# Earlier activation transposes in the ternary FFN pipeline, and a new order of memory recall and transposes in the second attention's PSUM ring

A Trainium2 kernel in raw Bass, reviewed for correctness before it was run.

## The reference

~~~python
import numpy as np
import jax
import jax.numpy as jnp
def _softmax(x, axis=-1):
    return jax.nn.softmax(x, axis=axis)
def _gelu(x):
    return jax.nn.gelu(x, approximate=True)
def _silu(x):
    return jax.nn.silu(x)
def _sigmoid(x):
    return jax.nn.sigmoid(x)
def _layernorm(x, axis=-1, eps=1e-05):
    m = jnp.mean(x, axis=axis, keepdims=True)
    v = jnp.var(x, axis=axis, keepdims=True)
    return (x - m) / jnp.sqrt(v + eps)
def _scatter_add(tgt, idx, src, axis=0):
    return tgt.at[idx].add(src)
def _segment_sum(src, seg, n):
    return jax.ops.segment_sum(src, seg, n)
kernel_name = 'mk_macaron_d2_jaxref_r4_c1d1af'
def setup_inputs(seed: int=0):
    np.random.seed(seed)
    _w = jnp.asarray
    def _L0_attn_setup():
        import jax, jax.numpy as jnp
        import numpy as np
        B, L, D, H = (4, 1024, 256, 16)
        HD = D // H
        SCALE = 1.0 / np.sqrt(HD)
        key = jax.random.key(seed)
        ks = jax.random.split(key, 6)
        x = jax.random.normal(ks[0], (B, L, D), dtype=jnp.float32)
        Wqkv_w = jax.random.normal(ks[1], (3 * D, D), dtype=jnp.float32) * (1.0 / np.sqrt(D))
        Wqkv_b = jax.random.normal(ks[2], (3 * D,), dtype=jnp.float32) * 0.02
        out_w = jax.random.normal(ks[3], (D, D), dtype=jnp.float32) * (1.0 / np.sqrt(D))
        out_b = jax.random.normal(ks[4], (D,), dtype=jnp.float32) * 0.02
        gamma_raw = jax.random.uniform(ks[5], (H,), dtype=jnp.float32, minval=0.0, maxval=2.0)
        return {'x': x, 'Wqkv_w': Wqkv_w, 'Wqkv_b': Wqkv_b, 'out_w': out_w, 'out_b': out_b, 'gamma_raw': gamma_raw}
    _L0_attn_in = _L0_attn_setup()
    def _L0_ffn_setup():
        import jax, jax.numpy as jnp
        import numpy as np
        BLOCK = 16
        _GRID = jnp.array([0.0, 0.5, 1.0, 1.5, 2.0, 3.0, 4.0, 6.0], dtype=jnp.float32)
        _MID = jnp.array([0.25, 0.75, 1.25, 1.75, 2.5, 3.5, 5.0], dtype=jnp.float32)
        def fp4_quant_dequant(x):
            shape = x.shape
            xb = x.reshape(shape[:-1] + (shape[-1] // BLOCK, BLOCK))
            scale = jnp.max(jnp.abs(xb), axis=-1, keepdims=True) / 6.0
            scale = jnp.maximum(scale, jnp.float32(1e-12))
            xn = xb / scale
            idx = jnp.searchsorted(_MID, jnp.abs(xn))
            q = _GRID[idx] * jnp.sign(xn) * scale
            return q.reshape(shape)
        def fp4_linear(x, w):
            xq = fp4_quant_dequant(x)
            wq = fp4_quant_dequant(w)
            return jnp.einsum('bsk,nk->bsn', xq, wq)
        key = jax.random.key(seed)
        k1, k2, k3, k4 = jax.random.split(key, 4)
        H, I = (256, 704)
        x = jax.random.normal(k1, (4, 1024, H), dtype=jnp.float32)
        w_gate = jax.random.normal(k2, (I, H), dtype=jnp.float32) * 0.02
        w_up = jax.random.normal(k3, (I, H), dtype=jnp.float32) * 0.02
        w_down = jax.random.normal(k4, (H, I), dtype=jnp.float32) * 0.02
        return {'x': x, 'w_gate': w_gate, 'w_up': w_up, 'w_down': w_down}
    _L0_ffn_in = _L0_ffn_setup()
    def _L1_attn_setup():
        import jax, jax.numpy as jnp
        import numpy as np
        EPS = 1e-06
        def elu1(x):
            return jax.nn.elu(x) + 1.0
        key = jax.random.key(seed)
        ks = jax.random.split(key, 8)
        B, S, H, NH, M = (1, 512, 256, 16, 4)
        D = H // NH
        scale = 1.0 / np.sqrt(H)
        return {'hidden_states': jax.random.normal(ks[0], (B, S, H), jnp.float32), 'w_q': jax.random.normal(ks[1], (H, H), jnp.float32) * scale, 'w_k': jax.random.normal(ks[2], (H, H), jnp.float32) * scale, 'w_v': jax.random.normal(ks[3], (H, H), jnp.float32) * scale, 'w_o': jax.random.normal(ks[4], (H, H), jnp.float32) * scale, 'gate': jax.random.normal(ks[5], (NH,), jnp.float32), 'memories': jax.random.uniform(ks[6], (M, NH, D, D), jnp.float32), 'memory_norms': jax.random.uniform(ks[7], (M, NH, D), jnp.float32)}
    _L1_attn_in = _L1_attn_setup()
    def _L1_ffn_setup():
        import jax, jax.numpy as jnp
        import numpy as np
        EMB = 256
        FF = 4 * EMB
        def _ternary(w):
            scale = jnp.maximum(jnp.mean(jnp.abs(w)), 1e-08)
            w_t = jnp.clip(jnp.round(w / scale), -1.0, 1.0)
            return w + jax.lax.stop_gradient(w_t - w)
        key = jax.random.key(seed)
        kx, k1, k2, kb1, kb2 = jax.random.split(key, 5)
        x = jax.random.normal(kx, (4, 512, EMB), dtype=jnp.float32)
        lim1 = 1.0 / np.sqrt(EMB)
        lim2 = 1.0 / np.sqrt(FF)
        W1 = jax.random.uniform(k1, (FF, EMB), jnp.float32, -lim1, lim1)
        b1 = jax.random.uniform(kb1, (FF,), jnp.float32, -lim1, lim1)
        W2 = jax.random.uniform(k2, (EMB, FF), jnp.float32, -lim2, lim2)
        b2 = jax.random.uniform(kb2, (EMB,), jnp.float32, -lim2, lim2)
        return {'x': x, 'W1': W1, 'b1': b1, 'W2': W2, 'b2': b2}
    _L1_ffn_in = _L1_ffn_setup()
    _d = {'L0_attn_x': _L0_attn_in['x'], 'L0_attn_Wqkv_w': _L0_attn_in['Wqkv_w'], 'L0_attn_Wqkv_b': _L0_attn_in['Wqkv_b'], 'L0_attn_out_w': _L0_attn_in['out_w'], 'L0_attn_out_b': _L0_attn_in['out_b'], 'L0_attn_gamma_raw': _L0_attn_in['gamma_raw'], 'L0_ffn_w_gate': _L0_ffn_in['w_gate'], 'L0_ffn_w_up': _L0_ffn_in['w_up'], 'L0_ffn_w_down': _L0_ffn_in['w_down'], 'L1_attn_w_q': _L1_attn_in['w_q'], 'L1_attn_w_k': _L1_attn_in['w_k'], 'L1_attn_w_v': _L1_attn_in['w_v'], 'L1_attn_w_o': _L1_attn_in['w_o'], 'L1_attn_gate': _L1_attn_in['gate'], 'L1_attn_memories': _L1_attn_in['memories'], 'L1_attn_memory_norms': _L1_attn_in['memory_norms'], 'L1_ffn_W1': _L1_ffn_in['W1'], 'L1_ffn_b1': _L1_ffn_in['b1'], 'L1_ffn_W2': _L1_ffn_in['W2'], 'L1_ffn_b2': _L1_ffn_in['b2']}
    _x0 = _d['L0_attn_x']
    _d['L0_attn_x'] = jax.random.normal(jax.random.fold_in(jax.random.key(seed), 1), (8, 1024, 256), dtype=_x0.dtype)
    del _x0
    return _d
def reference(L0_attn_x, L0_attn_Wqkv_w, L0_attn_Wqkv_b, L0_attn_out_w, L0_attn_out_b, L0_attn_gamma_raw, L0_ffn_w_gate, L0_ffn_w_up, L0_ffn_w_down, L1_attn_w_q, L1_attn_w_k, L1_attn_w_v, L1_attn_w_o, L1_attn_gate, L1_attn_memories, L1_attn_memory_norms, L1_ffn_W1, L1_ffn_b1, L1_ffn_W2, L1_ffn_b2):
    def _L0_attn_ref(x, Wqkv_w, Wqkv_b, out_w, out_b, gamma_raw):
        import jax, jax.numpy as jnp
        import numpy as np
        B, L, D, H = (4, 1024, 256, 16)
        HD = D // H
        SCALE = 1.0 / np.sqrt(HD)
        b, l, dm = x.shape
        qkv = x @ Wqkv_w.T + Wqkv_b
        qkv = qkv.reshape(b, l, 3, H, HD).transpose(2, 0, 3, 1, 4)
        q, k, v = (qkv[0], qkv[1], qkv[2])
        k = k * SCALE
        g = jax.nn.sigmoid(gamma_raw)
        gb = g[None, :, None, None]
        qT = q.transpose(2, 0, 1, 3)
        kT = k.transpose(2, 0, 1, 3)
        vT = v.transpose(2, 0, 1, 3)
        def step(state, qkv_t):
            q_t, k_t, v_t = qkv_t
            state = gb * state + jnp.einsum('bhi,bhj->bhij', v_t, k_t)
            y_t = jnp.einsum('bhij,bhj->bhi', state, q_t)
            return (state, y_t)
        state0 = jnp.zeros((b, H, HD, HD), dtype=x.dtype)
        _, y = jax.lax.scan(step, state0, (qT, kT, vT))
        y = y.transpose(1, 0, 2, 3).reshape(b, l, dm)
        return y @ out_w.T + out_b
    def _L0_ffn_ref(x, w_gate, w_up, w_down):
        import jax, jax.numpy as jnp
        import numpy as np
        BLOCK = 16
        _GRID = jnp.array([0.0, 0.5, 1.0, 1.5, 2.0, 3.0, 4.0, 6.0], dtype=jnp.float32)
        _MID = jnp.array([0.25, 0.75, 1.25, 1.75, 2.5, 3.5, 5.0], dtype=jnp.float32)
        def fp4_quant_dequant(x):
            shape = x.shape
            xb = x.reshape(shape[:-1] + (shape[-1] // BLOCK, BLOCK))
            scale = jnp.max(jnp.abs(xb), axis=-1, keepdims=True) / 6.0
            scale = jnp.maximum(scale, jnp.float32(1e-12))
            xn = xb / scale
            idx = jnp.searchsorted(_MID, jnp.abs(xn))
            q = _GRID[idx] * jnp.sign(xn) * scale
            return q.reshape(shape)
        def fp4_linear(x, w):
            xq = fp4_quant_dequant(x)
            wq = fp4_quant_dequant(w)
            return jnp.einsum('bsk,nk->bsn', xq, wq)
        gate = fp4_linear(x, w_gate)
        y = fp4_linear(x, w_up)
        h = jax.nn.silu(gate) * y
        return fp4_linear(h, w_down)
    def _L1_attn_ref(hidden_states, w_q, w_k, w_v, w_o, gate, memories, memory_norms):
        import jax, jax.numpy as jnp
        import numpy as np
        EPS = 1e-06
        def elu1(x):
            return jax.nn.elu(x) + 1.0
        B, S, H = hidden_states.shape
        NH = gate.shape[0]
        D = H // NH
        def proj(w):
            return (hidden_states @ w.T).reshape(B, S, NH, D).transpose(0, 2, 1, 3)
        q, k, v = (proj(w_q), proj(w_k), proj(w_v))
        sq = elu1(q)
        sk = elu1(k)
        out_m = jnp.einsum('bhsd,mhde->mbhse', sq, memories)
        rel = jnp.einsum('bhsd,mhd->mbhs', sq, memory_norms)
        out_m = out_m / jnp.clip(rel, EPS, None)[..., None]
        weights = jax.nn.softmax(rel.mean(axis=-1), axis=0)
        mem_out = jnp.einsum('mbhse,mbh->bhse', out_m, weights)
        kv = jnp.einsum('bhsd,bhse->bhsde', sk, v)
        kv_cum = jnp.cumsum(kv, axis=2)
        k_cum = jnp.cumsum(sk, axis=2)
        num = jnp.einsum('bhsd,bhsde->bhse', sq, kv_cum)
        den = jnp.clip(jnp.einsum('bhsd,bhsd->bhs', sq, k_cum), EPS, None)
        local = num / den[..., None]
        g = jax.nn.sigmoid(gate)[None, :, None, None]
        out = g * mem_out + (1.0 - g) * local
        out = out.transpose(0, 2, 1, 3).reshape(B, S, H)
        return out @ w_o.T
    def _L1_ffn_ref(x, W1, b1, W2, b2):
        import jax, jax.numpy as jnp
        import numpy as np
        EMB = 256
        FF = 4 * EMB
        def _ternary(w):
            scale = jnp.maximum(jnp.mean(jnp.abs(w)), 1e-08)
            w_t = jnp.clip(jnp.round(w / scale), -1.0, 1.0)
            return w + jax.lax.stop_gradient(w_t - w)
        h = jnp.einsum('bsd,fd->bsf', x, _ternary(W1)) + b1
        h = jax.nn.gelu(h, approximate=False)
        out = jnp.einsum('bsf,df->bsd', h, _ternary(W2)) + b2
        return out
    x = L0_attn_x
    x = x + 0.5 * _L0_ffn_ref(_layernorm(x, axis=-1), L0_ffn_w_gate, L0_ffn_w_up, L0_ffn_w_down)
    x = x + _L0_attn_ref(_layernorm(x, axis=-1), L0_attn_Wqkv_w, L0_attn_Wqkv_b, L0_attn_out_w, L0_attn_out_b, L0_attn_gamma_raw)
    x = x + 0.5 * _L0_ffn_ref(_layernorm(x, axis=-1), L0_ffn_w_gate, L0_ffn_w_up, L0_ffn_w_down)
    x = x + 0.5 * _L1_ffn_ref(_layernorm(x, axis=-1), L1_ffn_W1, L1_ffn_b1, L1_ffn_W2, L1_ffn_b2)
    x = x + _L1_attn_ref(_layernorm(x, axis=-1), L1_attn_w_q, L1_attn_w_k, L1_attn_w_v, L1_attn_w_o, L1_attn_gate, L1_attn_memories, L1_attn_memory_norms)
    x = x + 0.5 * _L1_ffn_ref(_layernorm(x, axis=-1), L1_ffn_W1, L1_ffn_b1, L1_ffn_W2, L1_ffn_b2)
    return x
_drawn_inputs = setup_inputs
def setup_inputs(seed=0):
    import zlib
    import numpy as np
    out = dict(_drawn_inputs(seed))
    spreads = {}
    factors = {'L0_attn_out_b': 6.417,
     'L1_attn_w_q': 103.216,
     'L1_attn_w_k': 200.0,
     'L1_attn_w_v': 8.0,
     'L1_attn_w_o': 8.0,
     'L1_attn_gate': 8.0,
     'L1_attn_memories': 180.964,
     'L1_attn_memory_norms': 129.458,
     'L1_ffn_b1': 8.0,
     'L1_ffn_b2': 200.0,
     'L0_ffn_w_gate': 2.67}
    for name, (base, spread) in spreads.items():
        noise = np.random.default_rng([zlib.crc32(name.encode()), seed]).standard_normal(out[name].shape)
        drawn = base * np.exp(spread * noise) if base else spread * noise
        out[name] = jnp.asarray(drawn.astype(out[name].dtype))
    for name, factor in factors.items():
        out[name] = (out[name] * factor).astype(out[name].dtype)
    return out
~~~

## The kernel before

This version passed the check below.

Parts that the change does not touch are left out, as marked.

~~~python
from contextlib import ExitStack
import concourse.bass as bass
from concourse import mybir
P = 128
D = 256
NT = 64
NS = 16
NF = 704
NG = 2 * NF
FF = 1024
EPS_LN = 1e-5
EPS_A = 1e-6
MAGIC = 4194304.0
STEP = 1.5 * MAGIC
NUDGE = 1.0 - 2.0 ** -22
F32 = mybir.dt.float32
R32 = mybir.dt.float32r
ALU = mybir.AluOpType
ACT = mybir.ActivationFunctionType
AX = mybir.AxisListType.X
def macaron(nc, x, wgu, wd, wqkv, bqkv, bv, wo0, bo0, gam, w1, b1, w2, b2, aw, awo, gate, mem, mnorm, cst, out):
    pwd = nc.dram_tensor("pw_scratch", [16, 256], F32, kind="Internal").ap()
    top = ExitStack()
    with top:
        def sb(stack, name, shape, dt=F32):
            return stack.enter_context(nc.sbuf_tensor(name, shape, dt))
        def sem(name):
            return top.enter_context(nc.semaphore("s_" + name))
        PSA = top.enter_context(nc.psum_tensor("ps", [P, 4096], F32))
        PS = [PSA[:, 512 * i:512 * i + 512] for i in range(8)]
# ... lines 31 to 39 left out
        X = sb(top, "X", [P, NT, D])
# ... lines 41 to 51 left out
        XN = sb(top, "XN", [P, 4, D])
        XTH = [sb(top, f"XTH{i}", [P, 2, 512], R32) for i in range(2)]
        XTL = [sb(top, f"XTL{i}", [P, 2, 512], R32) for i in range(2)]
        xf = XN[:, :, :].rearrange("p j d -> p (j d)")
        lay0 = ExitStack()
        WGH = sb(lay0, "WGH", [P, 2, NG], R32)
        WGL = sb(lay0, "WGL", [P, 2, NG], R32)
        XV = sb(lay0, "fXV", [P, 4 * D])
# ... lines 60 to 63 left out
        SG = [sb(f0, f"fSG{i}", [P, NF]) for i in range(2)]
        H = [sb(f0, f"fH{i}", [P, NF]) for i in range(2)]
        V = [sb(f0, f"fV{i}", [P, NF]) for i in range(2)]
        HX = [sb(f0, f"fHX{i}", [P, NF]) for i in range(2)]
# ... lines 68 to 76 left out
        WDH = sb(lay0, "WDH", [P, 6, D], R32)
        WDL = sb(lay0, "WDL", [P, 6, D], R32)
# ... lines 79 to 83 left out
        HTH = [sb(turned_sb, f"fHTH{i}", [P, 6, P], R32) for i in range(2)]
        HTL = [sb(turned_sb, f"fHTL{i}", [P, 6, P], R32) for i in range(2)]
        HTF = sb(turned_sb, "fHTF", [P, 6, P])
        turned_sb.close()
        WN = sb(f0, "WN", [P, 11, D])
        WDN = sb(f0, "WDN", [P, 2, NF])
# ... lines 90 to 95 left out
        KM = [sb(lay0, "a0km0", [P, 2, 1024]), KMb]
        QP = [sb(lay0, "a0qp0", [P, 2, 512]), QPb]
# ... lines 98 to 107 left out
        DT = sb(lay0, "a0DT", [P, 2, 4, 64])
        KD = sb(lay0, "a0KD", [P, 16])
        GQ = sb(lay0, "a0GQ", [P, 2, 64])
        bdp = sb(lay0, "a0bdp", [P, 32])
        par25 = sb(lay0, "a0par", [P, 2])
        VP = [sb(lay0, f"a0vp{i}", [P, 2, D]) for i in range(2)]
        QT = [sb(lay0, "a0qt0", [P, 2, 512]), QTb]
        KT = [sb(lay0, "a0kt0", [P, 2, 512]), KTb]
# ... lines 116 to 122 left out
        SQ = [sb(a1, f"a1sq{i}", [P, 2, 512]) for i in range(4)]
        SK = sb(a1, "a1sk", [P, 2, 512])
# ... lines 125 to 127 left out
        NU = [sb(a1, f"a1nu{i}", [P, 384]) for i in range(2)]
# ... lines 129 to 131 left out
        CF = [sb(a1, f"a1cf{i}", [P, 64]) for i in range(2)]
        RM = [sb(a1, f"a1rm{i}", [P, 64]) for i in range(2)]
# ... lines 134 to 136 left out
        PRY = sb(a1, "a1pry", [P, 1536])
        RC = sb(a1, "a1rc", [P, 10, 80])
        a1WO = sb(a1, "a1wo", [P, 2, D])
        MBC = sb(a1, "a1mb", [P, 2, 128])
        TR = sb(a1, "a1tr", [P, 64])
        ON = sb(a1, "a1on", [P, 2, 32])
# ... lines 143 to 159 left out
        L = sb(a1w, "a1l", [P, 10, 384])
        PR = [PRY[:, 0:1024], PR2[:, :]]
        Y = [PRY[:, 1024:1280], PRY[:, 1280:1536]]
# ... lines 163 to 172 left out
        def stats(dve, S, i, k):
            F = 16 * S + i
# ... lines 175 to 191 left out
        def spread(pool, S, i):
            F = 16 * S + i
# ... lines 194 to 204 left out
        def norm(act, S, i, rows=range(4)):
            F = 16 * S + i
# ... lines 207 to 305 left out
        def x_turn_pe(pe, S, i, k):
            F = 16 * S + i
            if i < NS:
                pe.wait_ge(s_qxx, 8 * S + i + 1)
            else:
                pe.wait_ge(s_xn, F + 1)
            if F or k:
                pe.wait_ge(s_xl, 2 * F + k)
            turn_pe(pe, F, k, PS[3], XV if i < NS else xf)
# ... lines 315 to 763 left out
        def slots0():
            yield from [("p", 0, o) for o in range(4)]
            for n in range(NT + 2):
                if n < NT:
                    yield from [("v", n), *[("s", n, q) for q in range(4)]]
                    if n % 8 < 7:
                        yield ("u", n)
                if n >= 2:
                    yield ("o", n - 2)
                i = n // 4 + 1
                if n < NT and i < NS:
                    yield from {0: [("t", i, 0), ("t", i, 1)], 1: [("p", i, 0), ("p", i, 1)],
                                2: [("p", i, 2), ("p", i, 3)], 3: []}[n % 4]
                if n == NT - 1:
                    yield from [("t", i, 0), ("t", i, 1)]
        ring0 = numbered(slots0())
        order0 = list(ring0)
# ... lines 781 to 894 left out
        def attn0_proj(pe, i, os):
            F = 16 + i
# ... lines 897 to 904 left out
        def attn0_front(pe, n):
            i, j = n // 4, n % 4
            F = 16 + i
# ... lines 908 to 946 left out
        def attn0_pe(pe):
# ... lines 948 to 969 left out
            def enter(m):
                if m:
                    pe.wait_ge(s_ye, m)
                for h in range(2):
                    j = 2 * m + h
                    if j % 16:
                        pe.wait_ge(s_ss, stated(j - 1))
                        ts = slice(128 * (m % 4) + 64 * h, 128 * (m % 4) + 64 * h + 64)
                        for k in range(2):
                            for q in range(4):
                                gs = slice(32 * q, 32 * q + 32)
                                c = 128 * k + 64 * h
                                t = pe.matmul(PS[6][gs, c:c + 64], a0S[(j - 1) % 4][gs, k, :],
                                              QP[(m // 4) % 2][gs, k, ts],
                                              start=(k == 0 and (h == 0 or m % 8 == 0)), stop=False,
                                              skip_group_check=True)
                        t.then_inc(s_it, 1)
# ... lines 987 to 1175 left out
        LAG = 5
# ... lines 1177 to 1229 left out
        MM = VK1[0][:, 0:128].rearrange("p (a e) -> p a e", e=16)
        MN = VK1[0][:, 128:136].rearrange("p (k m) -> p k m", k=2)
# ... lines 1232 to 1241 left out
        def attn1_set_act(act, n):
            k, cs = part1(n)
            if n == 0:
                act.wait_ge(d_aw, 32)
            if n == 2:
                act.wait_ge(s_a1v, 2)
            act.activation(a1WH[:, k, cs], a1WS[:, k, cs], ACT.Copy).then_inc(s_a1h, 1)
        def attn1_set_dve(dve, n):
            if n == 0:
                dve.wait_ge(d_a1, 32)
                dve.wait_ge(d_par, 16)
                dve.wait_ge(d_tri, 16)
                dve.wait_ge(s_on, 1)
                for b in range(2):
                    dve.tensor_scalar(MBC[:, :, :].rearrange("p k (m b e) -> p (k m) b e", b=2, e=16)[:, :, b, :], MM,
                                      par[:, b:b + 1], None, ALU.mult)
                    for k in range(2):
                        c = 36 + 8 * k + b
                        t = dve.tensor_scalar(S0[:, k, c:c + 8:2], MN[:, k, :], par[:, b:b + 1], None, ALU.mult)
                t.then_inc(s_mb, 1)
            if n == 1:
                for b in range(2):
                    dve.tensor_copy(TR[64 * b:64 * b + 64, :], tri[64 * b:64 * b + 64, 64 * b:64 * b + 64])
                dve.wait_ge(s_mb, 1)
                for s in a1S:
                    t = dve.tensor_copy(s[:, :, :], S0[:, :, :])
                t.then_inc(s_mb, 1)
            if n == 2:
                dve.wait_ge(s_g1a, 1)
                dve.tensor_scalar(gt[:, 1, :], gt[:, 1, :], 1.0, None, ALU.add).then_inc(s_g1, 1)
                dve.wait_ge(s_g1, 1)
                dve.reciprocal(gt[:, 2, :], gt[:, 1, :]).then_inc(s_g1, 1)
                dve.wait_ge(s_g1, 2)
                dve.tensor_scalar(gt[:, 3, :], gt[:, 2, :], -1.0, 1.0, ALU.mult, ALU.add).then_inc(s_g1, 1)
            if n == 3:
                dve.wait_ge(s_g1, 3)
                dve.wait_ge(d_aw, 32)
                for k in range(2):
                    v = a1WS[:, k, 512:768].rearrange("p (b e a) -> p b e a", b=2, e=16)
                    dve.tensor_tensor(v, v, off, ALU.mult).then_inc(s_a1v, 1)
            if n > 3:
                k, cs = part1(n - 4)
                dve.wait_ge(s_a1h, n - 3)
                dve.tensor_tensor(a1WL[:, k, cs], a1WS[:, k, cs], a1WH[:, k, cs].bitcast(F32),
                                  ALU.subtract).then_inc(s_a1l, 1)
        def attn1_set_pool(pool):
            ffn1_ready(pool)
            pool.wait_ge(s_xd, 64 * 2 + NT)
            pool.memset(S0[:, :, :], 0.0).then_inc(s_on, 1)
            for v in VP1:
                pool.memset(v[:, :, :], 0.0)
            pool.memset(ON[:, :, :], 0.0).then_inc(s_v1z, 1)
            pool.wait_ge(s_v1z, 1)
            for k in range(2):
                for b in range(2):
                    rows = slice(64 * b, 64 * b + 64)
                    c = 8 * (32 + 2 * k + b) + 4 * k
                    for v in VP1:
                        pool.memset(v[rows, :, c:c + 4], 1.0)
                    t = pool.memset(ON[rows, k, 2 * k + b:2 * k + b + 1], 1.0)
            t.then_inc(s_v1z, 1)
            pool.wait_ge(s_v1z, 2)
        def ffn1_turn(pe, S, i):
            F = 16 * S + i
            pe.wait_ge(s_xn, F + 1)
            for k in range(2):
                if i:
                    pe.wait_ge(s_xl, 2 * F - 1 + k)
                turn_pe(pe, F, k, PS[2 + k], xf)
        def ffn1_unit(pe, S, m):
            tb = 64 * (S - 3)
            i, f = m // 8, m % 8
            if S == 5 and m == 0:
                for s, v in emptied1(*order1[(len(order1) - 1) // 3 * 3]):
                    pe.wait_ge(s, v)
            if S == 5 and m == 4:
                pe.wait_ge(n_yte, NT)
                pe.wait_ge(s_xd, 64 * 5)
            if m < 8 * NS:
                F = 16 * S + i
                b = F % 2
                if f == 0:
                    pe.wait_ge(s_xl, 2 * F + 2)
                if m > 1:
                    pe.wait_ge(s_ge, tb + m - 1)
                fs = slice(128 * f, 128 * f + 128)
                for k in range(2):
                    pe.matmul(PS[m % 2][:, :], W1T[:, k, fs], XTH[b][:, k, :], start=(k == 0), stop=False)
                    t = pe.matmul(PS[m % 2][:, :], W1T[:, k, fs], XTL[b][:, k, :], start=False, stop=(k == 1))
                t.then_inc(s_u1, 1)
                if f == 4 and (i + 1 < NS or S == 3):
                    ffn1_turn(pe, S, i + 1)
            if m >= LAG:
                q = m - LAG
                i, f = q // 8, q % 8
                v, w = i % 2, q % 8
                pe.wait_ge(s_hl, tb + q + 1)
                if S == 3 and q == 8:
                    pe.wait_ge(s_xd, 64 * 2 + NT)
                if f == 0 and i > 1:
                    pe.wait_ge(s_xd, 64 * S + 4 * (i - 2) + 4)
                for j in range(4):
                    o = PS[4 + 2 * v + j // 2][:, 256 * (j % 2):256 * (j % 2) + 256]
                    js = slice(128 * j, 128 * j + 128)
                    pe.matmul(o, Hh[w][:, js], W2T[:, f, :], start=(f == 0 and j % 2 == 0), stop=False,
                              skip_group_check=True)
                    t = pe.matmul(o, Hl[w][:, js], W2T[:, f, :], start=False, stop=(f == 7),
                                  skip_group_check=True)
                t.then_inc(s_d1, 1)
        def ffn1_pe(pe, S):
            for m in range(7 if S == 3 else 0, 8 * NS + LAG):
                ffn1_unit(pe, S, m)
        def ffn1_unit_act(act, S, m):
            tb = 64 * (S - 3)
            i, f = m // 8, m % 8
            u, w = m % 4, m % 8
            act.wait_ge(s_u1, tb + m + 1)
            if m > 3:
                act.wait_ge(s_hl, tb + m - 3)
            act.activation(Hf[u][:, :], PS[m % 2][:, :], ACT.Gelu, bias=B1[:, f:f + 1]).then_inc(s_ge, 1)
            act.wait_ge(s_ge, tb + m + 1)
            if m > 7:
                act.wait_ge(s_d1, tb + m - 7)
            act.activation(Hh[w][:, :], Hf[u][:, :], ACT.Copy).then_inc(s_hh, 1)
            if f == 0 and (0 < i < NS - 1 or i == NS - 1 and S == 3):
                norm(act, *chunk(16 * S + i + 1), (3,))
            if f == 4 and (i + 1 < NS or S == 3):
                if i > 0:
                    act.wait_ge(s_u1, tb + 8 * (i - 1) + 8)
                for k in range(2):
                    turn_act(act, 16 * S + i + 1, k, PS[2 + k])
            if f > 4 and (i + 2 < NS or i + 2 == NS and S == 3):
                norm(act, *chunk(16 * S + i + 2), (f - 5,))
            if S == 3 and f == 6 and 3 < i < 8:
                attn1_set_act(act, i - 4)
        def ffn1_act(act, S):
            if S == 5:
                act.wait_ge(n_mo, NT)
            for m in range(5 if S == 3 else 0, 8 * NS):
                ffn1_unit_act(act, S, m)
        def ffn1_unit_dve(dve, S, m):
            tb = 64 * (S - 3)
            i, f = m // 8, m % 8
            if m < 8 * NS:
                dve.wait_ge(s_hh, tb + m + 1)
                dve.tensor_tensor(Hl[m % 8][:, :], Hf[m % 4][:, :], Hh[m % 8][:, :].bitcast(F32),
                                  ALU.subtract).then_inc(s_hl, 1)
                if f < 3 and (i + 2 < NS or i + 2 == NS and S == 3):
                    for k in ((0, 1), (2, 3), (4, 5, 6, 7))[f]:
                        stats(dve, *chunk(16 * S + i + 2), k)
                if f == 6 and (i + 1 < NS or S == 3):
                    if i > 0:
                        dve.wait_ge(s_u1, tb + 8 * (i - 1) + 8)
                    for k in range(2):
                        low_dve(dve, 16 * S + i + 1, k, PS[2 + k])
                if S == 3 and f == 3 and 1 < i < 10:
                    attn1_set_dve(dve, i - 2)
                if S == 3 and f == 3 and i == NS - 1:
                    for k in range(8):
                        stats(dve, 4, 1, k)
            q = m - LAG
            if q >= 0 and q % 8 == 7:
                i = q // 8
                v = i % 2
                dve.wait_ge(s_d1, tb + q + 1)
                dve.wait_ge(s_xb, 8 * S - 8 + i + 1)
                for j in range(4):
                    o = PS[4 + 2 * v + j // 2][:, 256 * (j % 2):256 * (j % 2) + 256]
                    n = 4 * i + j
                    dve.scalar_tensor_tensor(out=X[:, n, :], in0=o, scalar=0.5, in1=X[:, n, :], op0=ALU.mult,
                                             op1=ALU.add).then_inc(s_xd, 1)
        def ffn1_dve(dve, S):
            for m in range(5 if S == 3 else 0, 8 * NS + LAG):
                ffn1_unit_dve(dve, S, m)
        def ffn1_pool(pool, S):
            for i in range(NS):
                add_bias(pool, S, i, B2[:, :], 0)
                if i + 2 < NS or S == 3:
                    spread(pool, *chunk(16 * S + i + 2))
                if S == 3 and i == 0:
                    attn1_set_pool(pool)
        def store_sp(sp):
            for i in range(NS):
                sp.wait_ge(s_xd, 64 * 5 + 4 * i + 4)
                sp.dma_start(out[512 * i:512 * i + 512, :].rearrange("(j p) d -> p j d", p=P),
                             X[:, 4 * i:4 * i + 4, :]).then_inc(d_out, 16)
            sp.wait_ge(d_out, 16 * NS)
        d_v1 = [sem("d_v1a"), sem("d_v1b")]
        n_pj, n_er, n_el, n_km = sem("n_pj"), sem("n_er"), sem("n_el"), sem("n_km")
        n_vk, n_vke, n_sc, n_am, n_av, n_it = sem("n_vk"), sem("n_vke"), sem("n_sc"), sem("n_am"), sem("n_av"), sem("n_it")
        n_up, n_ss, n_nu, n_lx, n_le, n_rc = sem("n_up"), sem("n_ss"), sem("n_nu"), sem("n_lx"), sem("n_le"), sem("n_rc")
        n_loc, n_rsum, n_wz, n_wx, n_cf = sem("n_loc"), sem("n_rsum"), sem("n_wz"), sem("n_wx"), sem("n_cf")
        n_mo, n_pr, n_p, n_yx, n_yte, n_op = sem("n_mo"), sem("n_pr"), sem("n_p"), sem("n_yx"), sem("n_yte"), sem("n_op")
        FAR = 10
        before1 = lambda j: 15 * (j // 16) + j % 16
        after1 = lambda j: 15 * (j // 16) + min(j % 16 + 1, 15)
        def slots1():
            yield from [("p", 0, 0), ("p", 0, 1)]
            for n in range(NT + FAR + 1):
                i, j = n // 4 + 1, n % 4
                if n < NT:
                    yield from [("v", n), ("s", n, 0), ("s", n, 1)]
                far = [("m", n - FAR, 0), ("m", n - FAR, 1)] if 0 <= n - FAR < NT else []
                yield from [("l", n), *far] if n < NT else [*far, ("l", n)]
                if n < NT:
                    yield from {0: [("t", i)], 1: [("p", i, 0)], 2: [("p", i, 1)], 3: []}[j if i < NS or j == 0 else 3]
                if n > FAR:
                    yield ("o", n - FAR - 1)
                if n % 8 == 1 and 8 < n < NT + 2:
                    yield ("w", n // 8 - 1)
        ring1 = numbered(slots1())
        order1 = list(ring1)
        pair1 = lambda *name: PSA[:, 1024 * (ring1[name] % 3):1024 * (ring1[name] % 3) + 1024]
        half1 = lambda c, *name: pair1(*name)[:, 512 * c:512 * c + 512]
        def emptied1(kind, n, g=0):
            if kind == "l":
                return ([(n_le, n - 1)] if 0 <= n - 2 < NT else []) + ([(n_yte, n - FAR)] if n > FAR else [])
            return [{"t": (s_xl, 128 + 2 * n + 2), "p": (n_el, 4 * n + 2 * g + 2), "v": (n_vke, n + 1),
                     "s": (n_am, 2 * n + g + 1), "m": (n_pr, 2 * n + g + 1), "o": (s_xd, 256 + n + 1),
                     "w": (n_wz, 7 * n + 1)}[kind]]
        def attn1_ready(e):
            e.wait_ge(s_a1l, 4)
            e.wait_ge(s_mb, 2)
            e.wait_ge(s_v1z, 2)
        def attn1_sp(sp):
            attn1_ready(sp)
            for n in range(NT):
                sp.wait_ge(n_vke, n + 1)
                if n > 1:
                    sp.wait_ge(n_av, n - 1)
                    sp.wait_ge(n_up, after1(2 * (n - 2) + 1))
                for m in range(2):
                    for h in range(2):
                        sp.dma_start(VP1[n % 2][64 * m:64 * m + 64, h, 128 * m:128 * m + 128],
                                     VK1[n % 2][64 * h:64 * h + 64, 128 * m:128 * m + 128]).then_inc(d_v1[n % 2], 16)
        def attn1_pe(pe):
            def take(*name):
                at = ring1[name]
                if at >= 3:
                    for s, v in emptied1(*order1[at - 3]):
                        pe.wait_ge(s, v)
                return pair1(*name)
            def turn_x(i):
                bank = take("t", i)
                pe.wait_ge(s_xn, 64 + i + 1)
                for k in range(2):
                    turn_pe(pe, 64 + i, k, bank[:, 512 * k:512 * k + 512], xf)
            def proj(i, g):
                F = 64 + i
                bank = take("p", i, g)
                pe.wait_ge(s_xl, 2 * F + 2)
                for c in range(2):
                    o = 2 * g + c
                    sl = slice(128 * o, 128 * o + 128)
                    for k in range(2):
                        t = mm3(pe, bank[:, 512 * c:512 * c + 512], a1WH[:, k, sl], a1WL[:, k, sl],
                                XTH[F % 2][:, k, :], XTL[F % 2][:, k, :], k == 0, k == 1)
                    t.then_inc(n_pj, 1)
            def values_keys(n):
                i, j = n // 4, n % 4
                F = 64 + i
                ts = slice(128 * j, 128 * j + 128)
                bank = take("v", n)
                for k in range(2):
                    mm3(pe, bank[:, 0:256], XTH[F % 2][:, k, ts], XTL[F % 2][:, k, ts],
                        a1WH[:, k, 512:768], a1WL[:, k, 512:768], k == 0, k == 1)
                if j == 0:
                    pe.wait_ge(n_km, i + 1)
                for h in range(2):
                    for k in range(2):
                        c = 256 + 256 * h + 128 * k
                        ks = slice(256 * j + 128 * h, 256 * j + 128 * h + 128)
                        t = pe.transpose(bank[:, c:c + 128], KM1[i % 2][:, k, ks], ident[:, :])
                t.then_inc(n_vk, 1)
            def grow(m, h):
                j = 2 * m + h
                if j % 16 == 15:
                    return
                pe.wait_ge(d_v1[m % 2], 64 * (m // 2) + 64)
                pe.wait_ge(n_vke, m + 1)
                if j:
                    pe.wait_ge(n_ss, before1(j))
                for k in range(2):
                    for q in range(4):
                        c = 256 + 256 * h + 128 * k + 32 * q
                        t = pe.matmul(PS[7][32 * q:32 * q + 32, 36 * k:36 * k + 36], VK1[m % 2][:, c:c + 32],
                                      VP1[m % 2][:, h, 4 * k + q:288:8], start=(j % 16 == 0 and k == 0), stop=True,
                                      skip_group_check=True)
                t.then_inc(n_up, 1)
            def values(m):
                if m:
                    pe.wait_ge(n_nu, m)
                pe.wait_ge(n_am, 2 * m + 2)
                for h in range(2):
                    for k in range(2):
                        for q in range(4):
                            c = 128 * k + 64 * h
                            pe.matmul(PS[6][32 * q:32 * q + 32, c:c + 64], VP1[m % 2][:, h, 4 * k + q:256:8],
                                      a1A[:, 256 * q + c:256 * q + c + 64], start=(h == 0 and k == 0), stop=False,
                                      skip_group_check=True)
                for k in range(2):
                    for q in range(4):
                        c = 256 * q + 128 * k
                        t = pe.matmul(PS[6][32 * q:32 * q + 32, 256:384], ON[:, k, :], a1A[:, c:c + 128],
                                      start=False, stop=False, skip_group_check=True)
                t.then_inc(n_av, 1)
            def scores(n):
                i, j = n // 4, n % 4
                if j == 0:
                    pe.wait_ge(n_el, 4 * i + 2)
                banks = [take("s", n, g) for g in range(2)]
                for h in range(2):
                    ts = slice(128 * j + 64 * h, 128 * j + 64 * h + 64)
                    ks = slice(256 * j + 128 * h, 256 * j + 128 * h + 128)
                    for k in range(2):
                        for q in range(4):
                            gs = slice(32 * q, 32 * q + 32)
                            c = 512 * (q % 2) + 128 * k + 64 * h
                            t = pe.matmul(banks[q // 2][:, c:c + 64], KM1[i % 2][gs, k, ks], SQ[i % 4][gs, k, ts],
                                          start=True, stop=True)
                            if h == 1 and k == 1 and q % 2 == 1:
                                t.then_inc(n_sc, 1)
            def enter(m):
                i = m // 4
                for h in range(2):
                    j = 2 * m + h
                    s = a1S[(j - 1) % 4] if j % 16 else S0
                    if j % 16:
                        pe.wait_ge(n_ss, before1(j))
                    ts = slice(128 * (m % 4) + 64 * h, 128 * (m % 4) + 64 * h + 64)
                    for k in range(2):
                        for q in range(4):
                            gs = slice(32 * q, 32 * q + 32)
                            c = 128 * k + 64 * h
                            pe.matmul(PS[6][gs, c:c + 64], s[gs, k, 0:32], SQ[i % 4][gs, k, ts], start=False,
                                      stop=True, skip_group_check=True)
                    for k in range(2):
                        for q in range(4):
                            gs = slice(32 * q, 32 * q + 32)
                            c = 256 + 64 * h
                            t = pe.matmul(PS[6][gs, c:c + 64], s[gs, k, 32:64], SQ[i % 4][gs, k, ts], start=False,
                                          stop=(k == 1), skip_group_check=True)
                t.then_inc(n_it, 1)
            def recall(r):
                tq = slice(128 * (r % 4), 128 * (r % 4) + 128)
                banks = [take("m", r, g) for g in range(2)]
                for k in range(2):
                    for q in range(4):
                        gs = slice(32 * q, 32 * q + 32)
                        c = 512 * (q % 2) + 128 * k
                        t = pe.matmul(banks[q // 2][:, c:c + 128], SQ[(r // 4) % 4][gs, k, tq], MBC[gs, k, :],
                                      start=True, stop=True)
                t.then_inc(n_mo, 1)
            pe.wait_ge(s_ge, 8 * NS)
            proj(0, 0)
            proj(0, 1)
            pe.wait_ge(s_xd, 64 * 3 + 60)
            for n in range(NT + FAR + 1):
                m, p, r, y, i, j = n - 1, n - 2, n - FAR, n - FAR - 1, n // 4 + 1, n % 4
                if n < NT:
                    values_keys(n)
                if n == 1:
                    pe.wait_ge(s_xd, 64 * 3 + 64)
                if 0 <= m < NT:
                    grow(m, 0)
                    values(m)
                    grow(m, 1)
                if n < NT:
                    scores(n)
                if 0 <= m < NT:
                    enter(m)
                if n >= NT and r < NT:
                    recall(r)
                bank = take("l", n)
                if 0 <= p < NT:
                    pe.wait_ge(n_nu, p + 1)
                    for c in range(3):
                        t = pe.transpose(bank[:, 128 * c:128 * c + 128], NU[p % 2][:, 128 * c:128 * c + 128],
                                         ident[:, :])
                    t.then_inc(n_lx, 1)
                if y >= 0:
                    pe.wait_ge(n_p, 3 * y + 3)
                    for k in range(2):
                        t = pe.transpose(bank[:, 512 + 128 * k:640 + 128 * k], Y[y % 2][:, 128 * k:128 * k + 128],
                                         ident[:, :])
                    t.then_inc(n_yx, 1)
                if n < NT and r >= 0:
                    recall(r)
                if n < NT and j == 0:
                    turn_x(i)
                if n < NT and i < NS and j in (1, 2):
                    proj(i, j - 1)
                if y >= 0:
                    bank = take("o", y)
                    pe.wait_ge(n_yte, y + 1)
                    for k in range(2):
                        t = pe.matmul(bank[:, 0:256], a1YT[y % 2][:, 128 * k:128 * k + 128], a1WO[:, k, :],
                                      start=(k == 0), stop=(k == 1))
                    t.then_inc(n_op, 1)
                if n % 8 == 1 and 8 < n < NT + 2:
                    bt = n // 8 - 1
                    bank = take("w", bt)
                    pe.wait_ge(n_le, p + 1)
                    for c in range(8):
                        raw = L[:, (8 * bt + c) % 10, 256:384].rearrange("p (q c) -> p q c", q=4)
                        t = pe.matmul(bank[:, 0:64], ones[:, :], raw[:, :, 4:20], start=(c == 0), stop=(c == 7))
                    t.then_inc(n_rsum, 1)
        def attn1_act(act):
            def turn_x(i):
                if i > 1:
                    act.wait_ge(n_vk, 4 * (i - 2) + 4)
                for k in range(2):
                    turn_act(act, 64 + i, k, half1(k, "t", i))
            def proj(i, g):
                for c in range(2):
                    o = 2 * g + c
                    bank = half1(c, "p", i, g)
                    dst = SQ[i % 4][:, o, :] if o < 2 else SK[:, o - 2, :]
                    act.wait_ge(n_pj, 4 * i + o + 1)
                    if o < 2 and i > 3:
                        act.wait_ge(n_mo, 4 * (i - 4) + 4)
                        act.wait_ge(n_it, 4 * (i - 4) + 4)
                    if o >= 2 and i:
                        act.wait_ge(n_km, i)
                    act.activation(dst, bank, ACT.Relu, scale=-1.0).then_inc(n_er, 1)
                    act.wait_ge(n_er, 8 * i + 2 * o + 1)
                    act.activation(dst, dst, ACT.Exp, scale=-1.0).then_inc(n_er, 1)
            def keys(i):
                for k in range(2):
                    act.wait_ge(n_el, 4 * i + 2 + k + 1)
                    if i > 1:
                        act.wait_ge(n_sc, 8 * (i - 2) + 8)
                    for m in range(2):
                        t = act.activation(KM1[i % 2][:, k, :].rearrange("p (b m t) -> p b m t", b=8, m=2)[:, :, m, :],
                                           SK[:, k, :].rearrange("p (b t) -> p b t", b=8), ACT.Copy,
                                           scale=par[:, m:m + 1])
                t.then_inc(n_km, 1)
            norm(act, 4, 1)
            act.wait_ge(s_d1, 8 * NS)
            proj(0, 0)
            proj(0, 1)
            keys(0)
            for n in range(NT + FAR + 1):
                m, p, y, i, j = n - 1, n - 2, n - FAR - 1, n // 4 + 1, n % 4
                if n < NT:
                    act.wait_ge(n_vk, n + 1)
                    if n > 1:
                        act.wait_ge(n_up, after1(2 * (n - 2) + 1))
                        act.wait_ge(d_v1[n % 2], 64 * ((n - 2) // 2) + 64)
                    act.activation(VK1[n % 2][:, :], pair1("v", n)[:, 0:768], ACT.Copy).then_inc(n_vke, 1)
                if 0 <= m < NT:
                    act.wait_ge(n_it, m + 1)
                    if m > 1:
                        act.wait_ge(n_lx, m - 1)
                    act.activation(NU[m % 2][:, :], PS[6][:, 0:384], ACT.Copy).then_inc(n_nu, 1)
                if 0 <= p < NT:
                    act.wait_ge(n_lx, p + 1)
                    if p > 9:
                        act.wait_ge(n_p, 3 * (p - 10) + 3)
                    act.activation(L[:, p % 10, :], half1(0, "l", n)[:, 0:384], ACT.Copy).then_inc(n_le, 1)
                if y >= 0:
                    act.wait_ge(n_yx, y + 1)
                    if y > 1:
                        act.wait_ge(n_op, y - 1)
                    act.activation(a1YT[y % 2][:, :], half1(1, "l", n)[:, 0:256], ACT.Copy).then_inc(n_yte, 1)
                if n < NT and j == 0:
                    turn_x(i)
                if n < NT and i < NS:
                    if j in (1, 2):
                        proj(i, j - 1)
                    if j == 3:
                        keys(i)
                if n % 8 == 1 and 8 < n < NT + 2:
                    bt = n // 8 - 1
                    act.wait_ge(n_wz, 7 * bt + 3)
                    act.activation(RM[bt % 2][:, :], RM[bt % 2][:, :], ACT.Exp).then_inc(n_wx, 1)
                if n < NT and j == 1:
                    norm(act, *chunk(64 + i + 1))
        def attn1_dve(dve):
# ... lines 1721 to 1765 left out
            for n in range(NT + FAR + 1):
# ... lines 1767 to 1773 left out
                if n % 8 == 2 and 8 < n < NT + 3:
                    bt = n // 8 - 1
                    R = RM[bt % 2]
# ... lines 1777 to 1821 left out
                if n % 8 == 1 and 8 < n < NT + 2:
                    bt = n // 8 - 1
                    R = RM[bt % 2]
# ... lines 1825 to 1917 left out
def kernel(L0_attn_x, L0_attn_Wqkv_w, L0_attn_Wqkv_b, L0_attn_out_w, L0_attn_out_b, L0_attn_gamma_raw,
# ... lines 1919 to 1921 left out
    import concourse.bacc as bacc
    from concourse.bass_utils import run_bass_kernel_spmd as run
    a = np.asarray
    c = np.ascontiguousarray
# ... lines 1926 to 1959 left out
    aps = [nc.dram_tensor("in_" + k, v.shape, mybir.dt.from_np(v.dtype), kind="ExternalInput").ap()
           for k, v in ins.items()]
    out = nc.dram_tensor("out_0", (8192, 256), F32, kind="ExternalOutput").ap()
# ... lines 1963 to 1966 left out
~~~

## The change

In the ternary FFN, the transpose of the next chunk's normalised activations moves one unit earlier on TensorE and ScalarE (f 4 to 3). The low-half subtraction on VectorE follows it (f 6 to 5), so that `XTH` and `XTL` are ready sooner for the next chunk's first unit. In the second attention, `recall(r)` is issued before the `l` transposes on every trip, as the tail already did. `slots1` gets the same order, so the ring of three PSUM bank pairs still matches TensorE's program.

~~~diff
--- before.py
+++ after.py
@@ -1328,9 +1328,9 @@
                 for k in range(2):
                     pe.matmul(PS[m % 2][:, :], W1T[:, k, fs], XTH[b][:, k, :], start=(k == 0), stop=False)
                     t = pe.matmul(PS[m % 2][:, :], W1T[:, k, fs], XTL[b][:, k, :], start=False, stop=(k == 1))
                 t.then_inc(s_u1, 1)
-                if f == 4 and (i + 1 < NS or S == 3):
+                if f == 3 and (i + 1 < NS or S == 3):
                     ffn1_turn(pe, S, i + 1)
             if m >= LAG:
                 q = m - LAG
                 i, f = q // 8, q % 8
@@ -1364,9 +1364,9 @@
                 act.wait_ge(s_d1, tb + m - 7)
             act.activation(Hh[w][:, :], Hf[u][:, :], ACT.Copy).then_inc(s_hh, 1)
             if f == 0 and (0 < i < NS - 1 or i == NS - 1 and S == 3):
                 norm(act, *chunk(16 * S + i + 1), (3,))
-            if f == 4 and (i + 1 < NS or S == 3):
+            if f == 3 and (i + 1 < NS or S == 3):
                 if i > 0:
                     act.wait_ge(s_u1, tb + 8 * (i - 1) + 8)
                 for k in range(2):
                     turn_act(act, 16 * S + i + 1, k, PS[2 + k])
@@ -1388,9 +1388,9 @@
                                   ALU.subtract).then_inc(s_hl, 1)
                 if f < 3 and (i + 2 < NS or i + 2 == NS and S == 3):
                     for k in ((0, 1), (2, 3), (4, 5, 6, 7))[f]:
                         stats(dve, *chunk(16 * S + i + 2), k)
-                if f == 6 and (i + 1 < NS or S == 3):
+                if f == 5 and (i + 1 < NS or S == 3):
                     if i > 0:
                         dve.wait_ge(s_u1, tb + 8 * (i - 1) + 8)
                     for k in range(2):
                         low_dve(dve, 16 * S + i + 1, k, PS[2 + k])
@@ -1441,9 +1441,9 @@
                 i, j = n // 4 + 1, n % 4
                 if n < NT:
                     yield from [("v", n), ("s", n, 0), ("s", n, 1)]
                 far = [("m", n - FAR, 0), ("m", n - FAR, 1)] if 0 <= n - FAR < NT else []
-                yield from [("l", n), *far] if n < NT else [*far, ("l", n)]
+                yield from [*far, ("l", n)]
                 if n < NT:
                     yield from {0: [("t", i)], 1: [("p", i, 0)], 2: [("p", i, 1)], 3: []}[j if i < NS or j == 0 else 3]
                 if n > FAR:
                     yield ("o", n - FAR - 1)
@@ -1609,9 +1609,9 @@
                 if n < NT:
                     scores(n)
                 if 0 <= m < NT:
                     enter(m)
-                if n >= NT and r < NT:
+                if 0 <= r < NT:
                     recall(r)
                 bank = take("l", n)
                 if 0 <= p < NT:
                     pe.wait_ge(n_nu, p + 1)
@@ -1624,10 +1624,8 @@
                     for k in range(2):
                         t = pe.transpose(bank[:, 512 + 128 * k:640 + 128 * k], Y[y % 2][:, 128 * k:128 * k + 128],
                                          ident[:, :])
                     t.then_inc(n_yx, 1)
-                if n < NT and r >= 0:
-                    recall(r)
                 if n < NT and j == 0:
                     turn_x(i)
                 if n < NT and i < NS and j in (1, 2):
                     proj(i, j - 1)
~~~

## The check

The check is the build for the chip, then a run in the instruction-level simulator with its race detector on. The run must end, and the outputs must be finite and agree with the reference within bounds. The ways it can end:

A. it passes
B. a data race: two accesses to the same memory (SBUF, PSUM or DRAM) that nothing orders, a PSUM bank conflict among them
C. a semaphore race: a wait that different increments can meet, or an increment or clear that is not ordered with a wait and can change what the wait sees
D. deadlock or hang: instructions wait on each other for ever, whether the build finds the cycle, the simulator stops, or the run times out
E. NaN or inf turns up in an output or on the way
F. wrong values: finite, but they differ from the reference by more than the check allows
G. a read of memory that was never written or still holds another tile's data, or an access out of bounds
H. the build refuses the kernel: no space, an operand or instruction that the hardware rules do not allow, or a check of the builder such as low-precision accumulation
I. the chip stops the program with an error

## The review, before the run

**1. PS[2] and PS[3] when S = 5 begins (least trust).** `ffn1_turn` writes `PS[2 + k]`, which is pair 1 of attention 1's ring. The hand-over from attention to FFN has two steps:
- At m = 0, TensorE waits for the last ring entry on pair 0.
- At m = 4, it runs `pe.wait_ge(n_yte, NT)` and `pe.wait_ge(s_xd, 64 * 5)`.

The first turn used to sit at m = 4, after those waits. It now sits at m = 3, and the waits did not move.

Who holds pair 1 last? The ring has 2 first `p` + 192 `v`/`s` + 128 `m` + 75 `l` + 16 `t` + 30 `p` + 64 `o` + 8 `w` = 515 entries. The tail is `("l",73)` at 511, `("o",62)` at 512, `("l",74)` at 513 and `("o",63)` at 514. Since 514 % 3 = 1, `("o",63)` fills PS[2][:, 0:256]. `emptied1` says it is free at s_xd = 256 + 64 = 320, when VectorE has added it into X. The m = 0 wait uses entry 513, `("l",74)`, which gives only n_yte >= 64. TensorE had already waited for that before issuing `o` 63.

Could another wait order VectorE's read before the m = 3 transposes?
- `s_xn >= 82`: ScalarE normalises chunk 81 at n = 61, before `o` 63 exists.
- `s_xl >= 161 + k`: this is the low half of chunk 80, turned at n = 60.
- `s_ge >= tb + 2` at m = 3: ScalarE's Gelu of units 0 and 1, which wait only for `s_u1` (and `n_mo` once). ScalarE first waits for `s_hl` at m = 4.
- TensorE first waits for `s_hl` at m = 5.

None of these passes through VectorE after `o` 63. VectorE's read of PS[2] and TensorE's transpose into PS[2] are therefore unordered. Units 0 to 3 and two Gelus probably leave time for the read, so the values may come out right. The order is still missing, and on the chip this is the same bank and quadrants, which the Trainium skill's PSUM page calls a collision. PS[3] is safe: its last user, `("l",73)`, is covered by n_yte.

**2. The same move at S = 3.** The turn of chunk 49 waits for chunk 48's `s_xl`. TensorE units 0 to 6 and ScalarE units 0 to 4 are issued from omitted code, so m = 3 stays there on both engines. VectorE's m = 5 is still in its own `range(5, ...)`. A hang needs chunk 49's norm between ScalarE units 3 and 4, which seems unlikely.

**3. Steady-state FFN.** Row 3 of the next chunk's norm is at f = 0, before f = 3. Bank reuse is held by `s_xl >= 2F-1+k`. `XTH` and `XTL` reuse is held by `s_u1 >= tb + 8*(i-1) + 8`. Counts per chunk are unchanged. Safe.

**4. Ring order against TensorE order.** Both are now v, s, s, m, m, l, t or p, o, w. Every reader finds its pair by name. Safe.

**5. Deadlock in attention 1.** In the steady state, `l` now waits for `n_am` 2n+2, and `t` or `p` waits for `n_pr`. This hangs if VectorE, in one trip, does l-dependent work before the score mask, or t- or p-dependent work before the recall products. Its body is omitted. The natural order avoids both.

**6. SQ, Y and the m banks.** At n = 4a+1, recall r = 4a-9 precedes the projection that reuses `SQ[i % 4]`. Y has two buffers, and Y(r-2) is transposed a trip before recall r. The tail already ran in this order. Safe.

**7. Shapes, dtypes, accumulation flags, numerics.** Unchanged. No new uninitialised read.

A 0.09, B 0.74, C 0.01, D 0.12, E 0.01, F 0.02, G 0.01, H 0.00, I 0.00

Forecast: B.

## The result

The version failed with a data race.

~~~text
PsumBankConflict: PSUM bank conflict (core 0): PE WRITE(ps) and the earlier DVE READ(ps) both use PSUM bank 2, partitions 0-31, and nothing orders them: the earlier instruction is DVE instruction #3992 and engine PE is only synchronized with DVE instructions through #3990. Two engines may not access one 2048-byte PSUM bank within the same 32-partition quadrant at the same time, reads included and whether or not their bytes overlap (here partitions 0-127 on DVE and 0-127 on PE): the bank is one single-ported RAM per partition and the hardware does not arbitrate. On trn2 the NEFF runs to completion and NRT reports TRAINIUM_NC_ERROR_TYPE_PSUM_COLLISION (NRT_EXEC_COMPLETED_WITH_ERR, code 1004), a colliding read can return corrupted data and a colliding Activation or DVE write is mostly dropped; measured for every pairing of a PE write, an Activation read or write and a DVE read or write in one block, clean across quadrants and across banks. Order the two with a semaphore wait, or put them on different banks. (neuron-cc's scheduler fences such pairs, in a pass concourse does not run; Tile serializes the accesses to each PSUM bank.)
Prior Instruction I-18767 : DVE TensorTensor wait:S[s_n_op]>=64 out=[dt.float32@X_set+16128:[[16384, 128], [1, 256]]] in=[dt.float32@ps_set+1024:[[4096, 128], [1, 256]], dt.float32@X_set+16128:[[16384, 128], [1, 256]]] op=AluOpType.add  update:S[s_xd]++1
Current Instruction I-43919 :  PE Matmult wait:S[s_xl]>=161 out=[dt.float32@ps_set+1024:[[4096, 128], [1, 128]]] in=[dt.float32@ident_set:[[128, 128], [1, 128]], dt.float32@XN_set:[[1024, 128], [1, 128]]] start_tensor_calc=True stop_tensor_calc=True is_transpose=True tile_size=(128, 128) tile_position=(0, 0) 
~~~

## The repair

A later version passed the same check. Against the failing version:

~~~diff
--- before.py
+++ after.py
@@ -1308,33 +1308,33 @@
                 if i:
                     pe.wait_ge(s_xl, 2 * F - 1 + k)
                 turn_pe(pe, F, k, PS[2 + k], xf)
         def ffn1_unit(pe, S, m):
             tb = 64 * (S - 3)
             i, f = m // 8, m % 8
             if S == 5 and m == 0:
                 for s, v in emptied1(*order1[(len(order1) - 1) // 3 * 3]):
                     pe.wait_ge(s, v)
-            if S == 5 and m == 4:
-                pe.wait_ge(n_yte, NT)
-                pe.wait_ge(s_xd, 64 * 5)
             if m < 8 * NS:
                 F = 16 * S + i
                 b = F % 2
                 if f == 0:
                     pe.wait_ge(s_xl, 2 * F + 2)
                 if m > 1:
                     pe.wait_ge(s_ge, tb + m - 1)
                 fs = slice(128 * f, 128 * f + 128)
                 for k in range(2):
                     pe.matmul(PS[m % 2][:, :], W1T[:, k, fs], XTH[b][:, k, :], start=(k == 0), stop=False)
                     t = pe.matmul(PS[m % 2][:, :], W1T[:, k, fs], XTL[b][:, k, :], start=False, stop=(k == 1))
                 t.then_inc(s_u1, 1)
+                if S == 5 and m == 3:
+                    pe.wait_ge(n_yte, NT)
+                    pe.wait_ge(s_xd, 64 * 5)
                 if f == 3 and (i + 1 < NS or S == 3):
                     ffn1_turn(pe, S, i + 1)
             if m >= LAG:
                 q = m - LAG
                 i, f = q // 8, q % 8
                 v, w = i % 2, q % 8
                 pe.wait_ge(s_hl, tb + q + 1)
                 if S == 3 and q == 8:
                     pe.wait_ge(s_xd, 64 * 2 + NT)
~~~

## Which parts matter

Each of these was run through the same check:

- only the part of the repair at lines 1317 to 1319 (from `if S == 5 and m == 4:`) of the failing version: failed with a data race, as before
- only the part of the repair at lines 1332 to 1332 (from `if f == 3 and (i + 1 < NS or S == 3):`) of the failing version: passed the check

## Why

**The fault.** The change moves TensorE's turn of the next chunk from `if f == 4 and (i + 1 < NS or S == 3):` to `f == 3`. The hand-over from the second attention to the last FFN pass stays behind, under the literal `if S == 5 and m == 4:`. That block holds `pe.wait_ge(n_yte, NT)` and `pe.wait_ge(s_xd, 64 * 5)`. Before the change, the first turn of pass 5 came at m = 4, after these waits in TensorE's program. After it, the turn comes at m = 3, ahead of them.

**Who still holds the bank.** The attention ring has 515 entries. The last, `("o", 63)`, is number 514, and 514 % 3 = 1, so its result lies in `PS[2][:, 0:256]`. VectorE adds it into X and increments `s_xd`. `emptied1` gives the matching release as `s_xd` = 256 + 63 + 1 = 320, which is `64 * 5`.

**What TensorE has waited for by m = 3.**
- At m = 0 it waits on ring entry 513, `("l", 74)`, which means only `n_yte` >= 64. TensorE had already met that before issuing the matmuls of `o` 63.
- `s_ge` >= tb + 2 leads back to ScalarE's first Gelus. ScalarE first waits for `s_hl` in this pass at m = 4.
- `ffn1_turn(pe, 5, 1)` has F = 81. It waits for `s_xn` >= 82 and then `s_xl` >= 161. The latter counts the low half of chunk 80, whose transpose was issued at n = 60.

None of these follows VectorE's read of `o` 63.

**The tool's message, read back.** The earlier instruction reads `ps_set+1024`. Since 1024 = 2 × 512, this is `PS[2]`. It adds into `X_set+16128`, and 16128 = 63 × 256, so it is `o` 63. It waits for `s_n_op` >= 64 and increments `s_xd`. The later instruction is a TensorE transpose into the same offset, with `wait:S[s_xl]>=161`. That is the k = 0 half of the turn for F = 81. TensorE is ordered with VectorE only through #3990, and the read is #3992.

**What cures it.** The repair puts the same two waits under `if S == 5 and m == 3:`, just before the turn and after the unit's up matmuls. `s_xd` >= 320 cannot be met until VectorE has finished the add of `o` 63, so the transpose into `PS[2]` now follows the read. This is a true order, not a silenced check. The up matmuls of unit 3 need no part of it, because they write only `PS[0]` or `PS[1]`.

The runs of parts agree. Adding the block at line 1332 alone passes. Deleting the m == 4 block alone fails with the race as before. The deletion is therefore tidying: once the waits stand at m = 3, the same waits at m = 4 are already met.

**What is not involved.** The repair leaves the moves on ScalarE and VectorE, the new order in `slots1` and the moved `recall(r)` as they are, and it passes. For n >= NT the ring order was already `[*far, ("l", n)]`, so the last entries and their banks did not change.

**Not settled.** The message does not name instruction #3990. The effect of the race on values was not shown, because the check stopped at the conflict. The runs do not separate the two waits: `s_xd` alone at m = 3, with `n_yte` left at m = 4, was not run.

## On a chip

The harm is possible but its timing is not shown: the Trainium skill's PSUM page says that a TensorE write and a VectorE access to one bank and quadrant at once raise `PSUM_COLLISION`, and that colliding reads mostly return wrong data. A read that came after the transpose would also add foreign values into block 63 of X. By the code, TensorE runs 16 up matmuls and waits for two Gelus between `o` 63 and the turn, so a real overlap may be rare.

## The review in hindsight

The review forecast B and named the exact pair: VectorE's read of `o` 63 in `PS[2]` against the first turn's transpose of pass 5. Two steps decided it. It counted the ring to 514 % 3 = 1, and it then followed each wait before m = 3 (`s_xn`, `s_xl`, `s_ge`, the m = 0 wait) back to its source and found none that passed VectorE after `o` 63. The `s_xl` >= 161 it gave is the wait in the tool's message.

One case was left open. In the steady-state paragraph it says, rightly for that state, that reuse of `XTH` and `XTL` is held by `s_u1 >= tb + 8*(i-1) + 8`. That wait stands under `if i > 0:`, so the first turn of each pass does not have it, and the review does not say what covers `XTH` and `XTL` there. For pass 5, ScalarE's earlier `n_vk` wait for n = 63 covers `XTH`. The omission did no harm, and the repaired version passes with that guard unchanged.

The chance of 0.12 for a hang rested on lines that are left out. The repaired version keeps the same new order on all engines and passes, so there is no hang there.

## What to carry to other kernels

When an operation is moved earlier in one engine's program, list the waits that used to stand before it and check that each still does, above all those placed by a literal trip number such as `S == 5 and m == 4`. At a hand-over between phases, compute the last user of each PSUM bank from the ring, and name the wait by which the next writer learns that this user has finished. A wait on a semaphore of the right engine is not enough: its count must belong to an instruction at or after the access in question.
